# Mixed Mamba and mixture-of-experts layer in raw Bass: ordering of the scan, the h_ring reads and the carry copies across the eight chunks

A Trainium2 kernel in raw Bass, reviewed for correctness before it was run.

## The reference

~~~python
import numpy as np
import jax
import jax.numpy as jnp
def _softmax(x, axis=-1):
    return jax.nn.softmax(x, axis=axis)
def _gelu(x):
    return jax.nn.gelu(x, approximate=True)
def _silu(x):
    return jax.nn.silu(x)
def _sigmoid(x):
    return jax.nn.sigmoid(x)
def _layernorm(x, axis=-1, eps=1e-05):
    m = jnp.mean(x, axis=axis, keepdims=True)
    v = jnp.var(x, axis=axis, keepdims=True)
    return (x - m) / jnp.sqrt(v + eps)
def _scatter_add(tgt, idx, src, axis=0):
    return tgt.at[idx].add(src)
def _segment_sum(src, seg, n):
    return jax.ops.segment_sum(src, seg, n)
kernel_name = 'mk_prb_d1_jaxref_r8_3d02a6'
def setup_inputs(seed: int=0):
    np.random.seed(seed)
    _w = jnp.asarray
    def _L0_attn_setup():
        import jax, jax.numpy as jnp
        import numpy as np
        D_MODEL = 128
        D_STATE = 16
        EXPAND = 2
        D_INNER = EXPAND * D_MODEL
        BATCH = 8
        SEQ = 256
        def _linear_init(key, fan_in, shape):
            bound = 1.0 / np.sqrt(fan_in)
            return jax.random.uniform(key, shape, jnp.float32, -bound, bound)
        def _silu(v):
            return v * jax.nn.sigmoid(v)
        key = jax.random.key(seed)
        ks = jax.random.split(key, 9)
        x = jax.random.normal(ks[0], (BATCH, SEQ, D_MODEL), jnp.float32)
        W_in = _linear_init(ks[1], D_MODEL, (D_MODEL, 2 * D_INNER))
        b_in = _linear_init(ks[2], D_MODEL, (2 * D_INNER,))
        W_x = _linear_init(ks[3], D_INNER, (D_INNER, 2 * D_STATE))
        b_x = _linear_init(ks[4], D_INNER, (2 * D_STATE,))
        W_dt = _linear_init(ks[5], D_INNER, (D_INNER, D_INNER))
        b_dt = _linear_init(ks[6], D_INNER, (D_INNER,))
        W_out = _linear_init(ks[7], D_INNER, (D_INNER, D_MODEL))
        b_out = _linear_init(ks[8], D_INNER, (D_MODEL,))
        A = jnp.tile(jnp.arange(1, D_STATE + 1, dtype=jnp.float32), (D_INNER, 1))
        A_log = jnp.log(A)
        D_param = jnp.ones((D_INNER,), jnp.float32)
        return dict(x=x, W_in=W_in, b_in=b_in, W_x=W_x, b_x=b_x, W_dt=W_dt, b_dt=b_dt, W_out=W_out, b_out=b_out, A_log=A_log, D_param=D_param)
    _L0_attn_in = _L0_attn_setup()
    def _L0_ffn_setup():
        import jax, jax.numpy as jnp
        import numpy as np
        BEST_K = 2
        def _expert(xf, w1, w3, w2):
            return jax.nn.silu(xf @ w1) * (xf @ w3) @ w2
        key = jax.random.key(seed)
        ks = jax.random.split(key, 9)
        E, S_sh, D, H = (8, 2, 128, 64)
        B, S = (2, 256)
        w = lambda k, shape: jax.random.normal(k, shape, dtype=jnp.float32) * 0.02
        return {'x': jax.random.normal(ks[0], (B, S, D), dtype=jnp.float32), 'router_w': w(ks[1], (D, E)), 'router_b': jnp.zeros((E,), dtype=jnp.float32), 'routed_w1': w(ks[2], (E, D, H)), 'routed_w3': w(ks[3], (E, D, H)), 'routed_w2': w(ks[4], (E, H, D)), 'shared_w1': w(ks[5], (S_sh, D, H)), 'shared_w3': w(ks[6], (S_sh, D, H)), 'shared_w2': w(ks[7], (S_sh, H, D))}
    _L0_ffn_in = _L0_ffn_setup()
    _d = {'L0_attn_x': _L0_attn_in['x'], 'L0_attn_W_in': _L0_attn_in['W_in'], 'L0_attn_b_in': _L0_attn_in['b_in'], 'L0_attn_W_x': _L0_attn_in['W_x'], 'L0_attn_b_x': _L0_attn_in['b_x'], 'L0_attn_W_dt': _L0_attn_in['W_dt'], 'L0_attn_b_dt': _L0_attn_in['b_dt'], 'L0_attn_W_out': _L0_attn_in['W_out'], 'L0_attn_b_out': _L0_attn_in['b_out'], 'L0_attn_A_log': _L0_attn_in['A_log'], 'L0_attn_D_param': _L0_attn_in['D_param'], 'L0_ffn_router_w': _L0_ffn_in['router_w'], 'L0_ffn_router_b': _L0_ffn_in['router_b'], 'L0_ffn_routed_w1': _L0_ffn_in['routed_w1'], 'L0_ffn_routed_w3': _L0_ffn_in['routed_w3'], 'L0_ffn_routed_w2': _L0_ffn_in['routed_w2'], 'L0_ffn_shared_w1': _L0_ffn_in['shared_w1'], 'L0_ffn_shared_w3': _L0_ffn_in['shared_w3'], 'L0_ffn_shared_w2': _L0_ffn_in['shared_w2']}
    _x0 = _d['L0_attn_x']
    _d['L0_attn_x'] = jax.random.normal(jax.random.fold_in(jax.random.key(seed), 1), (2, 2048, 128), dtype=_x0.dtype)
    del _x0
    return _d
def reference(L0_attn_x, L0_attn_W_in, L0_attn_b_in, L0_attn_W_x, L0_attn_b_x, L0_attn_W_dt, L0_attn_b_dt, L0_attn_W_out, L0_attn_b_out, L0_attn_A_log, L0_attn_D_param, L0_ffn_router_w, L0_ffn_router_b, L0_ffn_routed_w1, L0_ffn_routed_w3, L0_ffn_routed_w2, L0_ffn_shared_w1, L0_ffn_shared_w3, L0_ffn_shared_w2):
    def _L0_attn_ref(x, W_in, b_in, W_x, b_x, W_dt, b_dt, W_out, b_out, A_log, D_param):
        import jax, jax.numpy as jnp
        import numpy as np
        D_MODEL = 128
        D_STATE = 16
        EXPAND = 2
        D_INNER = EXPAND * D_MODEL
        BATCH = 8
        SEQ = 256
        def _linear_init(key, fan_in, shape):
            bound = 1.0 / np.sqrt(fan_in)
            return jax.random.uniform(key, shape, jnp.float32, -bound, bound)
        def _silu(v):
            return v * jax.nn.sigmoid(v)
        xz = x @ W_in + b_in
        x_proj, z = jnp.split(xz, 2, axis=-1)
        u = _silu(x_proj)
        A = -jnp.exp(A_log)
        x_dbl = u @ W_x + b_x
        Bm, Cm = jnp.split(x_dbl, 2, axis=-1)
        dt = jax.nn.softplus(u @ W_dt + b_dt)
        uT = jnp.swapaxes(u, 0, 1)
        dtT = jnp.swapaxes(dt, 0, 1)
        BT = jnp.swapaxes(Bm, 0, 1)
        CT = jnp.swapaxes(Cm, 0, 1)
        def step(h, inp):
            u_t, dt_t, B_t, C_t = inp
            dA = jnp.exp(dt_t[..., None] * A)
            h = h * dA + (dt_t * u_t)[..., None] * B_t[:, None, :]
            y_t = jnp.einsum('bds,bs->bd', h, C_t) + D_param * u_t
            return (h, y_t)
        h0 = jnp.zeros((x.shape[0], D_INNER, D_STATE), x.dtype)
        _, yT = jax.lax.scan(step, h0, (uT, dtT, BT, CT))
        y = jnp.swapaxes(yT, 0, 1)
        y = y * _silu(z)
        return y @ W_out + b_out
    def _L0_ffn_ref(x, router_w, router_b, routed_w1, routed_w3, routed_w2, shared_w1, shared_w3, shared_w2):
        import jax, jax.numpy as jnp
        import numpy as np
        BEST_K = 2
        def _expert(xf, w1, w3, w2):
            return jax.nn.silu(xf @ w1) * (xf @ w3) @ w2
        B, S, D = x.shape
        T = B * S
        xf = x.reshape(T, D)
        logits = xf @ router_w + router_b
        topk_vals, topk_idx = jax.lax.top_k(logits, BEST_K)
        sparse = jnp.full_like(logits, -jnp.inf)
        sparse = sparse.at[jnp.arange(T)[:, None], topk_idx].set(topk_vals)
        gates = jax.nn.softmax(sparse, axis=-1)
        routed = jax.vmap(_expert, in_axes=(None, 0, 0, 0))(xf, routed_w1, routed_w3, routed_w2)
        routed_out = jnp.einsum('etd,te->td', routed, gates)
        shared_out = jax.vmap(_expert, in_axes=(None, 0, 0, 0))(xf, shared_w1, shared_w3, shared_w2).sum(axis=0)
        return (routed_out + shared_out).reshape(B, S, D)
    x = L0_attn_x
    xn = _layernorm(x, axis=-1)
    x = x + _L0_attn_ref(xn, L0_attn_W_in, L0_attn_b_in, L0_attn_W_x, L0_attn_b_x, L0_attn_W_dt, L0_attn_b_dt, L0_attn_W_out, L0_attn_b_out, L0_attn_A_log, L0_attn_D_param) + _L0_ffn_ref(xn, L0_ffn_router_w, L0_ffn_router_b, L0_ffn_routed_w1, L0_ffn_routed_w3, L0_ffn_routed_w2, L0_ffn_shared_w1, L0_ffn_shared_w3, L0_ffn_shared_w2)
    return x
_drawn_inputs = setup_inputs
def setup_inputs(seed=0):
    import zlib
    import numpy as np
    out = dict(_drawn_inputs(seed))
    spreads = {'L0_attn_D_param': (1.0, 0.6), 'L0_ffn_router_b': (0.0, 0.8)}
    factors = {'L0_attn_b_in': 7.048,
     'L0_attn_W_x': 8.0,
     'L0_attn_b_x': 8.0,
     'L0_attn_W_dt': 8.0,
     'L0_attn_b_dt': 8.0,
     'L0_attn_A_log': 8.0,
     'L0_ffn_router_w': 8.0,
     'L0_ffn_routed_w1': 8.0,
     'L0_ffn_routed_w3': 8.0,
     'L0_ffn_routed_w2': 8.0,
     'L0_ffn_shared_w1': 8.0,
     'L0_ffn_shared_w3': 8.0,
     'L0_ffn_shared_w2': 8.0,
     'L0_attn_b_out': 7.206}
    for name, (base, spread) in spreads.items():
        noise = np.random.default_rng([zlib.crc32(name.encode()), seed]).standard_normal(out[name].shape)
        drawn = base * np.exp(spread * noise) if base else spread * noise
        out[name] = jnp.asarray(drawn.astype(out[name].dtype))
    for name, factor in factors.items():
        out[name] = (out[name] * factor).astype(out[name].dtype)
    return out
~~~

## The kernel before

This version failed with a data race:

~~~text
RaceCondition: Single-core race (core 0)
WRITE(h_ring) without proper synchronization with prior op READ(h_ring) which is DVE instruction #110, but this WRITE is only synchronized with DVE instructions through #109.
Prior Instruction I-1970 : DVE TensorScalarPtr wait:S[scanned]>=16 out=[dt.float32@carry_set:[[32, 128], [16, 2], [1, 8]]] in=[dt.float32@h_ring_set+511:[[8192, 128], [512, 16]], dt.float32@keep_set+1:[[16, 128], [1, 1]], dt.float32@keep_set+9:[[16, 128], [1, 1]]] op0=AluOpType.max reverse0=False op1=AluOpType.min reverse1=False apply_transpose=False is_tensor_scalar_addr=False is_scalar_tensor_tensor=False is_tensor_tensor_scan=False negate_second_output=False  update:S[carry_ready]++1
Current Instruction I-1975 : DVE TensorScalarPtr wait:S[decay_ready]>=17 out=[dt.float32@h_ring_set:[[8192, 128], [1, 512]]] in=[dt.float32@decay_ps_set:[[1024, 128], [1, 512]], dt.float32@carry_set+8:[[32, 128], [1, 1]], dt.float32@bx_dve_set:[[2048, 128], [1, 512]]] op0=AluOpType.mult reverse0=False op1=AluOpType.add reverse1=False apply_transpose=False is_tensor_scalar_addr=False is_scalar_tensor_tensor=True is_tensor_tensor_scan=True negate_second_output=False  update:S[scanned]++1
~~~

~~~python
import concourse.bass as bass
from concourse import mybir
from contextlib import ExitStack
F32 = mybir.dt.float32
BF16 = mybir.dt.bfloat16
U32 = mybir.dt.uint32
ALU = mybir.AluOpType
ACT = mybir.ActivationFunctionType
EXP_LN_SET = "natural_log_exp_and_others"
P = 128
BATCH, SEQ, D = 2, 2048, 128
INNER, STATES = 256, 16
KD = INNER // P
EXPERTS, SHARED, H = 8, 2, 64
EPT = P // H
RT = EXPERTS // EPT
ET = (EXPERTS + SHARED) // EPT
CHUNK = 512
NT = CHUNK // P
CHUNKS = BATCH * SEQ // CHUNK
CPB = SEQ // CHUNK
PARTS = 3
BC = 2 * STATES
SPREAD = PARTS * (BC + EXPERTS)
EPS = 1e-5
BIG = 3.4028234e38
POOL_B = [s for s in range(STATES) if s % 2 == 1]
DVE_B = [s for s in range(STATES) if s not in POOL_B]
assert 0 in DVE_B and len(POOL_B) % 2 == 0 and len(DVE_B) % 2 == 0
C_RING, Y_RING, BX_RING, H_RING = 4, 4, 2, 8
N_FIRST, N_WEIGHTS, N_SMALL = 5, 6, 10 + 2 * PARTS
ACT_STEPS, DVE_STEPS = 2 * 5, 2 * 6
S_STATS, S_NORM, S_Y = 0, 1, 2
S_PE = {"T": 2, "R": 3, "Z0": 3, "Z1": 4, "Z2": 4, "Z3": 5, "A0": 5, "A1": 6, "A2": 6, "A3": 7, "A4": 7,
        "O": 8, "X": 9, "D0": 10, "D1": 11, "M0": 11, "M1": 12, "M2": 12, "M3": 13, "M4": 14}
S_SILU, S_PART_2, S_RESID, S_DTU = 8, 10, 4, 13
JOBS = list(S_PE)
GATE_SLOTS = {j: S_PE[f"M{j}"] for j in range(RT)}
class Chunk:
    def __init__(self, k, turn=None):
        self.k, self.turn = k, turn
    def __add__(self, d):
        return Chunk(self.k + d, self.turn)
    def count(self, per, more):
        v = per * self.k + more
        return v if self.turn is None else self.turn * (2 * per) + v
    @property
    def index(self):
        return self.count(1, 0)
    @property
    def parity(self):
        return self.k % 2
def wait(eng, sem, chunk, per, more):
    if per * chunk.k + more > 0:
        eng.wait_ge(sem, chunk.count(per, more))
    else:
        assert chunk.turn is None
class Chain:
    def __init__(self, eng, sem):
        self.eng, self.sem, self.n, self.turn, self.per, self.base = eng, sem, 0, None, 0, 0
    def then_wait(self, ins):
        ins.then_inc(self.sem, 1)
        self.n += 1
        v = self.n
        self.eng.wait_ge(self.sem, v if self.turn is None else self.turn * self.per + v)
    def enter(self, turn, per):
        self.turn, self.per, self.base = turn, per, self.n
    def leave(self, turns):
        assert self.n - self.base == self.per, (self.n - self.base, self.per)
        self.n = self.base + turns * self.per
        self.turn = None
def spread_jobs(slot):
    jobs = []
    two, one = slot + 2, slot + 1
    if two % STATES in POOL_B:
        jobs.append(("B", two % STATES, two // STATES))
    if one % STATES in DVE_B:
        jobs.append(("B", one % STATES, one // STATES))
    jobs.append(("C", one % STATES, one // STATES))
    jobs += [("G", j, 1) for j in range(RT) if GATE_SLOTS[j] == slot]
    return jobs
B_ORDER = sorted(range(STATES), key=lambda s: (s - 2, 0) if s in POOL_B else (s - 1, 1))
SPREADS = [(slot, job) for slot in range(STATES) for job in spread_jobs(slot)]
START_SPREADS = [("G", j, 1) for j in range(RT)] + [job for job in spread_jobs(STATES - 1)]
assert [j for j in START_SPREADS[RT:]] == [job for _, job in SPREADS[-len(START_SPREADS) + RT:]]
assert len(SPREADS) % 2 == 0
def spread_bank(kind, which, ahead, start=False):
    if start:
        i = START_SPREADS.index((kind, which, ahead))
        return i % 2, START_SPREADS[i - 2] if i >= 2 else None
    jobs = [job for _, job in SPREADS]
    i = jobs.index((kind, which, ahead))
    before = jobs[i - 2] if i >= 2 else jobs[i - 2][:2] + (jobs[i - 2][2] - 1,)
    return (len(START_SPREADS) + i) % 2, before
def bank_of_spread(kind, which, ahead):
    return spread_bank(kind, which, ahead)[0]
def jobs_of(n):
    return [j for j in JOBS if j != "O" or n.k >= 2 or n.turn is not None]
def job_bank(n, job):
    jobs = jobs_of(n)
    first = len(JOBS) - 1
    base = 0 if n.k == 0 else first if n.k == 1 and n.turn is None else 2 * first + len(JOBS) * (n.k - 2)
    return (base + jobs.index(job)) % 2
def mixed_layer_program(nc, x, W_in, b_in, W_x, b_x, W_dt, b_dt, W_out, b_out, A_log, D_param,
                        router_w, router_b, routed_w1, routed_w3, routed_w2,
                        shared_w1, shared_w3, shared_w2, ident_c, selector_c, part_mask_c, iota_c, keep_c, out):
    x_v = x.rearrange("b s d -> (b s) d").rearrange("(c n p) d -> c p n d", n=NT, p=P)
    out_v = out.rearrange("b s d -> (b s) d").rearrange("(c n p) d -> c p n d", n=NT, p=P)
    ctx = ExitStack()
    with ctx:
        def sb(name, shape, dt=F32):
            return ctx.enter_context(nc.sbuf_tensor(name, shape, dt))
        def pb(name, shape):
            return ctx.enter_context(nc.psum_tensor(name, shape, F32))
        def sem(name):
            return ctx.enter_context(nc.semaphore(name))
        w_in = sb("w_in", [P, 2 * INNER])
        w_x3 = sb("w_x3", [P, KD, PARTS * BC])
        w_dt = sb("w_dt", [P, KD, INNER])
        w_out = sb("w_out", [P, KD, D])
        w_r = sb("w_r", [P, EXPERTS])
        w1 = sb("w1", [P, EXPERTS + SHARED, H])
        w3 = sb("w3", [P, EXPERTS + SHARED, H])
        w2 = sb("w2", [P, ET, D])
        bias_in = sb("bias_in", [P, 2 * KD])
        bias_x3 = sb("bias_x3", [SPREAD, 1])
        bias_dt = sb("bias_dt", [P, KD])
        bias_out = sb("bias_out", [P, D])
        bias_r = sb("bias_r", [P, EXPERTS])
        d_par = sb("d_par", [P, KD])
        a_log = sb("a_log", [P, KD, STATES])
        a_neg = sb("a_neg", [P, KD, STATES])
        ident = sb("ident", [P, P])
        selector = sb("selector", [SPREAD, BC + RT, P], BF16)
        part_mask = sb("part_mask", [SPREAD, 2])
        iota = sb("iota", [P, EXPERTS])
        keep = sb("keep", [P, 2, CHUNKS])
        minus_half = sb("minus_half", [P, NT])
        eps = sb("eps", [P, NT])
        seat = sb("seat", [P, 1])
        x_t = sb("x_t", [P, 2, NT, D])
        x_res = sb("x_res", [P, NT, D])
        stats = sb("stats", [P, NT, 6])
        mean_var = sb("mean_var", [P, NT, 2])
        var_eps = sb("var_eps", [P, NT])
        rstd = sb("rstd", [P, NT])
        xn = sb("xn", [P, NT, D])
        xn_t = sb("xn_t", [P, CHUNK])
        logits = sb("logits", [P, NT, EXPERTS])
        top = sb("top", [P, NT, 8])
        top_at = sb("top_at", [P, NT, 8], U32)
        top_f = sb("top_f", [P, NT, 2])
        diff = sb("diff", [P, NT])
        ratio = sb("ratio", [P, NT])
        total = sb("total", [P, NT])
        gate_1 = sb("gate_1", [P, NT])
        gate_2 = sb("gate_2", [P, NT])
        pick_1 = sb("pick_1", [P, NT, EXPERTS])
        pick_2 = sb("pick_2", [P, NT, EXPERTS])
        gates3 = sb("gates3", [P, NT, PARTS, EXPERTS])
        xz = sb("xz", [P, 2, 2 * KD, CHUNK])
        up = sb("up", [P, ET, CHUNK])
        hid = sb("hid", [P, 2, ET, CHUNK])
        part = sb("part", [SPREAD, CHUNK], BF16)
        parts = sb("parts", [SPREAD, 2, CHUNK], BF16)
        soft = sb("soft", [P, KD, CHUNK])
        dt = sb("dt", [P, 2, KD, CHUNK])
        dtu = sb("dtu", [P, 2, KD, CHUNK])
        yz = sb("yz", [P, KD, CHUNK])
        out_sb = sb("out_sb", [P, NT, D])
        carry = sb("carry", [P, KD, STATES])
        h_ring = sb("h_ring", [P, KD, H_RING, CHUNK])
        bx_dve = sb("bx_dve", [P, BX_RING, KD, CHUNK])
        bx_pool = sb("bx_pool", [P, BX_RING, KD, CHUNK])
        b_sb = sb("b_sb", [P, BX_RING, CHUNK])
        c_sb = sb("c_sb", [P, C_RING, CHUNK])
        hc = sb("hc", [P, Y_RING, KD, CHUNK])
        y_ps = pb("y_ps", [P, KD, CHUNK])
        decay_ps = pb("decay_ps", [P, KD, CHUNK])
        spread_ps = [pb(f"spread_ps{i}", [P, CHUNK]) for i in range(2)]
        job_ps = [pb(f"job_ps{i}", [P, CHUNK]) for i in range(2)]
        s_first = sem("first_loads")
        s_weights = sem("weights_loaded")
        s_small = sem("small_loaded")
        s_x = [sem("x_even_loaded"), sem("x_odd_loaded")]
        s_res = sem("residual_loaded")
        s_half = sem("minus_half_set")
        s_nobias = sem("gates_bias_zeroed")
        s_aexp = sem("a_exp_done")
        s_a = sem("a_ready")
        s_stats = sem("stats_ready")
        s_vareps = sem("var_eps_ready")
        s_rstd = sem("rstd_ready")
        s_xn = sem("xn_ready")
        s_T = sem("transposed")
        s_xnT = sem("xn_t_ready")
        s_R = sem("logits_done")
        s_logits = sem("logits_read")
        s_diff = sem("diff_ready")
        s_ratio = sem("ratio_ready")
        s_gates = sem("gates_ready")
        s_Z = sem("in_proj_done")
        s_xz = sem("in_proj_read")
        s_A = sem("w1_done")
        s_up = sem("w1_read")
        s_silu = sem("silu_done")
        s_upsilu = sem("up_silu_done")
        s_X = sem("x_dbl_done")
        s_p1 = sem("part1_ready")
        s_r1 = sem("rest1_ready")
        s_p2 = sem("part2_ready")
        s_parts = sem("parts_ready")
        s_D = sem("dt_proj_done")
        s_soft = sem("softplus_ready")
        s_dt = sem("dt_ready")
        s_dtu = sem("dtu_ready")
        s_M = sem("w3_done")
        s_hid = sem("hid_ungated")
        s_gated = sem("hid_gated")
        s_Bps = sem("b_spread")
        s_Cps = sem("c_spread")
        s_Gps = sem("gate_spread")
        s_Bsb = sem("b_copied")
        s_Csb = sem("c_copied")
        s_bxd = sem("bx_by_dve")
        s_bxp = sem("bx_by_pool")
        s_decay = sem("decay_ready")
        s_scan = sem("scanned")
        s_carry = sem("carry_ready")
        s_hc = sem("hc_ready")
        s_sum = sem("summed")
        s_skip = sem("skip_added")
        s_yz = sem("yz_ready")
        s_O = sem("out_proj_done")
        s_resid = sem("residual_biased")
        s_out = sem("out_added")
        s_sent = sem("out_sent")
        s_dve = sem("dve_step")
        s_act = sem("act_step")
        block = ctx.enter_context(nc.Block())
        def turns(eng, per_chunk, run, chain=None, per=0, pairs=(CHUNKS - 2) // 2):
            with eng.Fori(0, pairs) as t:
                if chain:
                    chain.enter(t, per)
                run(Chunk(1, t))
                run(Chunk(2, t))
                if chain:
                    chain.leave(pairs)
        @block.sync
        def _(sp):
            def load_x(c):
                wait(sp, s_xn, c, 1, -1)
                sp.dma_start(x_t[:, c.parity], x_v[c.index]).then_inc(s_x[c.parity], 16)
            def chunk_io(c, x_ahead=True):
                if x_ahead:
                    load_x(c + 2)
                if c.k >= 1:
                    wait(sp, s_out, c, 1, 0)
                    sp.dma_start(out_v[(c + -1).index], out_sb[:]).then_inc(s_sent, 16)
                    wait(sp, s_sent, c, 16, 0)
                sp.dma_start(x_res[:], x_v[c.index]).then_inc(s_res, 16)
            load_x(Chunk(0))
            sp.dma_start(ident[:], ident_c).then_inc(s_first, 16)
            sp.dma_start(w_r[:], router_w).then_inc(s_first, 16)
            sp.dma_start(w_in[:], W_in).then_inc(s_first, 16)
            load_x(Chunk(1))
            sp.dma_start(w1[:, 0:EXPERTS, :], routed_w1.rearrange("e d h -> d e h")).then_inc(s_first, 16)
            sp.dma_start(w1[:, EXPERTS:, :], shared_w1.rearrange("e d h -> d e h")).then_inc(s_first, 16)
            sp.dma_start(w_dt[:], W_dt.rearrange("(k p) n -> p k n", p=P)).then_inc(s_weights, 16)
            sp.dma_start(w3[:, 0:EXPERTS, :], routed_w3.rearrange("e d h -> d e h")).then_inc(s_weights, 16)
            sp.dma_start(w3[:, EXPERTS:, :], shared_w3.rearrange("e d h -> d e h")).then_inc(s_weights, 16)
            sp.dma_start(w_out[:], W_out.rearrange("(k p) n -> p k n", p=P)).then_inc(s_weights, 16)
            sp.dma_start(w2[:, 0:RT, :], routed_w2.rearrange("(j e) h d -> (e h) j d", e=EPT)).then_inc(s_weights, 16)
            sp.dma_start(w2[:, RT, :], shared_w2.rearrange("e h d -> (e h) d")).then_inc(s_weights, 16)
            chunk_io(Chunk(0))
            turns(sp, 1, chunk_io, pairs=2)
            chunk_io(Chunk(5))
            for k in (CHUNKS - 2, CHUNKS - 1):
                chunk_io(Chunk(k), x_ahead=False)
            sp.wait_ge(s_out, CHUNKS)
            sp.dma_start(out_v[CHUNKS - 1], out_sb[:]).then_inc(s_sent, 16)
            sp.wait_ge(s_sent, 16 * CHUNKS)
        @block.gpsimd
        def _(pool):
            def bias_rows(n):
                c = n + -2
                wait(pool, s_res, c, 16, 16)
                pool.tensor_tensor(x_res[:], x_res[:], bias_out[:].unsqueeze(1).to_broadcast([P, NT, D]),
                                   ALU.add).then_inc(s_resid, 1)
            def front(n, slot):
                if slot == S_STATS:
                    wait(pool, s_stats, n, 1, 1)
                    pool.tensor_tensor(var_eps[:], mean_var[:, :, 1], eps[:], ALU.add).then_inc(s_vareps, 1)
                    wait(pool, s_vareps, n, 1, 1)
                    pool.tensor_tensor(rstd[:], var_eps[:], minus_half[:], ALU.pow).then_inc(s_rstd, 1)
                if slot == S_DTU:
                    wait(pool, s_dt, n, KD, KD)
                    pool.tensor_tensor(dtu[:, n.parity], dt[:, n.parity], xz[:, n.parity, 0:KD],
                                       ALU.mult).then_inc(s_dtu, 1)
            def bx(c, s):
                k = POOL_B.index(s)
                if s == POOL_B[0]:
                    wait(pool, s_dtu, c, 1, 1)
                wait(pool, s_Bsb, c, len(POOL_B), k + 1)
                if k >= BX_RING:
                    wait(pool, s_scan, c, KD * STATES, KD * (POOL_B[k - BX_RING] + 1))
                else:
                    wait(pool, s_scan, c + -1, KD * STATES, KD * (POOL_B[k - BX_RING] + 1))
                pool.tensor_tensor(bx_pool[:, k % BX_RING], dtu[:, c.parity],
                                   b_sb[:, k % BX_RING].unsqueeze(1).to_broadcast([P, KD, CHUNK]),
                                   ALU.mult).then_inc(s_bxp, 1)
            def h_times_c(c, s):
                wait(pool, s_Csb, c, STATES, s + 1)
                wait(pool, s_scan, c, KD * STATES, KD * (s + 1))
                wait(pool, s_sum, c, STATES, s + 1 - Y_RING)
                pool.tensor_tensor(hc[:, s % Y_RING], h_ring[:, :, s % H_RING],
                                   c_sb[:, s % C_RING].unsqueeze(1).to_broadcast([P, KD, CHUNK]),
                                   ALU.mult).then_inc(s_hc, 1)
            def main(c, last=False):
                for slot in range(STATES):
                    two = slot + 2
                    if two % STATES in POOL_B and not (last and two >= STATES):
                        bx(c + two // STATES, two % STATES)
                    if not last:
                        front(c + 1, slot)
                    if slot == S_RESID and (c.k >= 1):
                        bias_rows(c + 1)
                    h_times_c(c, slot)
            pool.memset(minus_half[:], -0.5).then_inc(s_half, 1)
            pool.memset(eps[:], EPS).then_inc(s_half, 1)
            pool.wait_ge(s_half, 2)
            front(Chunk(0), S_STATS)
            front(Chunk(0), S_DTU)
            if 1 in POOL_B:
                bx(Chunk(0), 1)
            pool.wait_ge(s_small, 16 * N_SMALL)
            main(Chunk(0))
            turns(pool, 1, main)
            main(Chunk(CHUNKS - 1), last=True)
            bias_rows(Chunk(CHUNKS + 1))
        @block.scalar
        def _(act):
            chain = Chain(act, s_act)
            def front_job(n, job):
                ps = job_ps[job_bank(n, job)] if job in jobs_of(n) else None
                if job == "T":
                    wait(act, s_T, n, 1, 1)
                    nc.scalar.copy(xn_t[:], ps[:]).then_inc(s_xnT, 1)
                if job[0] == "Z":
                    m = int(job[1])
                    if m == 0:
                        wait(act, s_yz, n + -2, KD, KD)
                    wait(act, s_Z, n, 2 * KD, m + 1)
                    nc.scalar.activation(xz[:, n.parity, m], ps[:], ACT.Identity,
                                         bias=bias_in[:, m:m + 1]).then_inc(s_xz, 1)
                if job[0] == "A":
                    j = int(job[1])
                    wait(act, s_A, n, ET, j + 1)
                    nc.scalar.copy(up[:, j], ps[:]).then_inc(s_up, 1)
                if job == "X":
                    wait(act, s_X, n, 1, 1)
                    chain.then_wait(nc.scalar.activation(ps[0:SPREAD, :], ps[0:SPREAD, :], ACT.Identity,
                                                         bias=bias_x3[:, 0:1]))
                    nc.scalar.copy(part[:], ps[0:SPREAD, :]).then_inc(s_p1, 1)
                if job[0] == "D":
                    k = int(job[1])
                    wait(act, s_D, n, KD, k + 1)
                    chain.then_wait(nc.scalar.activation(soft[:, k], ps[:], ACT.Abs, bias=bias_dt[:, k:k + 1]))
                    nc.scalar.activation(ps[:], ps[:], ACT.Relu, bias=bias_dt[:, k:k + 1])
                    chain.then_wait(nc.scalar.activation(soft[:, k], soft[:, k], ACT.Exp, scale=-1.0))
                    nc.scalar.activation(soft[:, k], soft[:, k], ACT.Ln, bias=1.0).then_inc(s_soft, 1)
            def second_part(n):
                ps = job_ps[job_bank(n, "X")]
                wait(act, s_r1, n, 1, 1)
                nc.scalar.copy(part[:], ps[0:SPREAD, :]).then_inc(s_p2, 1)
            def silus(n):
                wait(act, s_xz, n, 2 * KD, 2 * KD)
                nc.scalar.activation(xz[:, n.parity], xz[:, n.parity], ACT.Silu).then_inc(s_silu, 1)
                wait(act, s_up, n, ET, ET)
                nc.scalar.activation(up[:], up[:], ACT.Silu).then_inc(s_upsilu, 1)
                nc.scalar.preload_act_table_set(EXP_LN_SET)
            def gate_ratio(n):
                wait(act, s_diff, n, 1, 1)
                nc.scalar.activation(ratio[:], diff[:], ACT.Exp).then_inc(s_ratio, 1)
            def front(n, slot):
                if slot == S_PART_2:
                    second_part(n)
                for job in JOBS:
                    if S_PE[job] == slot and job in ("T", "X") or S_PE[job] == slot and job[0] in "ZAD":
                        front_job(n, job)
                if slot == S_PE["R"] + 2:
                    gate_ratio(n)
                if slot == S_SILU:
                    silus(n)
            def decay(c, s):
                for k in range(KD):
                    if s == 0:
                        wait(act, s_dt, c, KD, k + 1)
                    wait(act, s_scan, c, KD * STATES, KD * (s - 1) + k + 1)
                    nc.scalar.activation(decay_ps[:, k], dt[:, c.parity, k], ACT.Exp,
                                         scale=a_neg[:, k, s:s + 1]).then_inc(s_decay, 1)
            def copy_c(c, s):
                wait(act, s_Cps, c, STATES, s + 1)
                wait(act, s_hc, c, STATES, s + 1 - C_RING)
                nc.scalar.copy(c_sb[:, s % C_RING], spread_ps[bank_of_spread("C", s, int(s == 0))][:]
                               ).then_inc(s_Csb, 1)
            def copy_b(c, s):
                k = POOL_B.index(s)
                wait(act, s_Bps, c, STATES, B_ORDER.index(s) + 1)
                wait(act, s_bxp, c, len(POOL_B), k + 1 - BX_RING)
                nc.scalar.copy(b_sb[:, k % BX_RING], spread_ps[bank_of_spread("B", s, int(s < 2))][:]
                               ).then_inc(s_Bsb, 1)
            def main(c, last=False):
                for slot in range(STATES):
                    one, two = slot + 1, slot + 2
                    if not (last and one >= STATES):
                        decay(c + one // STATES, one % STATES)
                    if two % STATES in POOL_B and not (last and two >= STATES):
                        copy_b(c + two // STATES, two % STATES)
                    if not (last and one >= STATES):
                        copy_c(c + one // STATES, one % STATES)
                    if not last:
                        front(c + 1, slot)
            small = [
                (a_log[:], A_log.rearrange("(k p) s -> p k s", p=P)),
                (bias_in[:], b_in),
                (bias_dt[:], b_dt),
                (d_par[:], D_param),
                (bias_out[:], b_out.rearrange("(a d) -> a d", a=1).to_broadcast([P, D])),
                (bias_r[:], router_b.rearrange("(a d) -> a d", a=1).to_broadcast([P, EXPERTS])),
                (selector[:], selector_c), (part_mask[:], part_mask_c), (iota[:], iota_c), (keep[:], keep_c),
            ]
            small += [(w_x3[:, :, q * BC:(q + 1) * BC], W_x.rearrange("(k p) n -> p k n", p=P)) for q in range(PARTS)]
            small += [(bias_x3[q * BC:(q + 1) * BC, :], b_x.rearrange("(n a) -> n a", a=1)) for q in range(PARTS)]
            assert len(small) == N_SMALL
            for dst, src in small:
                act.dma_start(dst, src).then_inc(s_small, 16)
            nc.scalar.preload_act_table_set(EXP_LN_SET)
            act.wait_ge(s_small, 16 * N_SMALL)
            act.wait_ge(s_nobias, 1)
            nc.scalar.activation(a_neg[:], a_log[:], ACT.Exp).then_inc(s_aexp, 1)
            for slot in range(STATES):
                front(Chunk(0), slot)
            act.wait_ge(s_a, 1)
            decay(Chunk(0), 0)
            if 1 in POOL_B:
                copy_b(Chunk(0), 1)
            copy_c(Chunk(0), 0)
            main(Chunk(0))
            turns(act, 1, main, chain, ACT_STEPS)
            main(Chunk(CHUNKS - 1), last=True)
        @block.vector
        def _(dve):
            chain = Chain(dve, s_dve)
            V = nc.vector
            def wide(ap):
                return ap.unsqueeze(2).to_broadcast([P, NT, EXPERTS])
            def norm_stats(n):
                if n.turn is None:
                    dve.wait_ge(s_x[n.parity], 16 * (n.k // 2 + 1))
                else:
                    dve.wait_ge(s_x[n.parity], n.turn * 16 + 16 * (n.k // 2 + 1))
                for t in range(NT):
                    ins = V.bn_stats(stats[:, t], x_t[:, n.parity, t])
                chain.then_wait(ins)
                V.memset(seat[:], 0.0)
                for t in range(NT):
                    ins = V.bn_aggr(mean_var[:, t], stats[:, t])
                ins.then_inc(s_stats, 1)
            def norm_apply(n):
                wait(dve, s_rstd, n, 1, 1)
                for t in range(NT):
                    ins = V.tensor_scalar(xn[:, t], x_t[:, n.parity, t], mean_var[:, t, 0:1], rstd[:, t:t + 1],
                                          ALU.subtract, ALU.mult)
                ins.then_inc(s_xn, 1)
            def route_top(n):
                ps = job_ps[job_bank(n, "R")]
                wait(dve, s_R, n, 1, 1)
                V.tensor_tensor(logits[:], ps[:, 0:NT * EXPERTS].rearrange("p (t e) -> p t e", t=NT),
                                bias_r[:].unsqueeze(1).to_broadcast([P, NT, EXPERTS]), ALU.add).then_inc(s_logits, 1)
                wait(dve, s_logits, n, 1, 1)
                V.memset(seat[:], 0.0)
                for t in range(NT):
                    ins = V.max(top[:, t], logits[:, t])
                chain.then_wait(ins)
                V.memset(seat[:], 0.0)
                for t in range(NT):
                    V.max_index(top_at[:, t], top[:, t], logits[:, t])
                V.tensor_tensor(diff[:], top[:, :, 1], top[:, :, 0], ALU.subtract).then_inc(s_diff, 1)
            def route_gates(n):
                wait(dve, s_ratio, n, 1, 1)
                V.tensor_copy(top_f[:], top_at[:, :, 0:2])
                chain.then_wait(V.tensor_scalar(total[:], ratio[:], 1.0, None, ALU.add))
                chain.then_wait(V.reciprocal(gate_1[:], total[:]))
                V.tensor_tensor(pick_1[:], iota[:].unsqueeze(1).to_broadcast([P, NT, EXPERTS]),
                                wide(top_f[:, :, 0]), ALU.is_equal)
                V.tensor_tensor(gate_2[:], ratio[:], gate_1[:], ALU.mult)
                chain.then_wait(V.tensor_tensor(pick_2[:], iota[:].unsqueeze(1).to_broadcast([P, NT, EXPERTS]),
                                                wide(top_f[:, :, 1]), ALU.is_equal))
                V.tensor_tensor(pick_1[:], pick_1[:], wide(gate_1[:]), ALU.mult)
                chain.then_wait(V.tensor_tensor(pick_2[:], pick_2[:], wide(gate_2[:]), ALU.mult))
                for q in range(PARTS):
                    ins = V.tensor_tensor(gates3[:, :, q], pick_1[:], pick_2[:], ALU.add)
                ins.then_inc(s_gates, 1)
            def take_part_1(n):
                ps = job_ps[job_bank(n, "X")]
                wait(dve, s_p1, n, 1, 1)
                V.scalar_tensor_tensor(ps[0:SPREAD, :], part[:], part_mask[:, 0:1], ps[0:SPREAD, :],
                                       ALU.mult, ALU.add).then_inc(s_r1, 1)
            def take_part_2(n):
                ps = job_ps[job_bank(n, "X")]
                wait(dve, s_p2, n, 1, 1)
                V.scalar_tensor_tensor(parts[:, n.parity], part[:], part_mask[:, 1:2], ps[0:SPREAD, :],
                                       ALU.mult, ALU.add).then_inc(s_parts, 1)
            def softplus_sum(n, k):
                wait(dve, s_soft, n, KD, k + 1)
                V.tensor_tensor(dt[:, n.parity, k], job_ps[job_bank(n, f"D{k}")][:], soft[:, k],
                                ALU.add).then_inc(s_dt, 1)
            def hidden(n, j):
                if j == 0:
                    wait(dve, s_upsilu, n, 1, 1)
                    wait(dve, s_O, n, 1, -1)
                wait(dve, s_M, n, ET, j + 1)
                V.tensor_tensor(hid[:, n.parity, j], job_ps[job_bank(n, f"M{j}")][:], up[:, j], ALU.mult).then_inc(s_hid, 1)
                if j < RT:
                    wait(dve, s_Gps, n, RT, j + 1)
                    wait(dve, s_hid, n, ET, j + 1)
                    V.tensor_tensor(hid[:, n.parity, j], spread_ps[gate_bank(n, j)][:], hid[:, n.parity, j],
                                    ALU.mult).then_inc(s_gated, 1)
            def gate_bank(n, j):
                start = n.k == 0
                return spread_bank("G", j, 1, start)[0]
            def front(n, slot):
                if slot == S_STATS:
                    norm_stats(n)
                if slot == S_NORM:
                    norm_apply(n)
                if slot == S_PE["R"] + 1:
                    route_top(n)
                if slot == S_PE["R"] + 2:
                    route_gates(n)
                if slot == S_PE["X"]:
                    take_part_1(n)
                if slot == S_PART_2:
                    take_part_2(n)
                for k in range(KD):
                    if slot == S_PE[f"D{k}"] + 1:
                        softplus_sum(n, k)
                for j in range(ET):
                    if slot == S_PE[f"M{j}"]:
                        hidden(n, j)
            def bx(c, s):
                k = DVE_B.index(s)
                if k == 0:
                    wait(dve, s_dtu, c, 1, 1)
                wait(dve, s_Bps, c, STATES, B_ORDER.index(s) + 1)
                ps = spread_ps[bank_of_spread("B", s, int(s == 0))]
                V.tensor_tensor(bx_dve[:, k % BX_RING], ps[:].unsqueeze(1).to_broadcast([P, KD, CHUNK]),
                                dtu[:, c.parity], ALU.mult).then_inc(s_bxd, 1)
            def scan(c, s):
                pool_made = s in POOL_B
                k = (POOL_B if pool_made else DVE_B).index(s)
                if pool_made:
                    wait(dve, s_bxp, c, len(POOL_B), k + 1)
                else:
                    wait(dve, s_bxd, c, len(DVE_B), k + 1)
                src = (bx_pool if pool_made else bx_dve)[:, k % BX_RING]
                if s % H_RING == 0:
                    if c.k == 0:
                        dve.wait_ge(s_carry, 1)
                    else:
                        wait(dve, s_carry, c, STATES // H_RING, s // H_RING)
                wait(dve, s_hc, c, STATES, s + 1 - H_RING)
                for d in range(KD):
                    wait(dve, s_decay, c, KD * STATES, KD * s + d + 1)
                    V.tensor_tensor_scan(h_ring[:, d, s % H_RING], decay_ps[:, d], src[:, d], carry[:, d, s:s + 1],
                                         ALU.mult, ALU.add).then_inc(s_scan, 1)
            def keep_carry(c, s):
                wait(dve, s_scan, c, KD * STATES, KD * (s + 1))
                following = (c + 1).index
                V.tensor_scalar(carry[:, :, s + 1 - H_RING:s + 1], h_ring[:, :, :, CHUNK - 1],
                                keep[:, 0, bass.ds(following, 1)], keep[:, 1, bass.ds(following, 1)],
                                ALU.max, ALU.min).then_inc(s_carry, 1)
            def finish_y(c):
                wait(dve, s_sum, c, STATES, STATES)
                for k in range(KD):
                    V.scalar_tensor_tensor(y_ps[:, k], xz[:, c.parity, k], d_par[:, k:k + 1], y_ps[:, k],
                                           ALU.mult, ALU.add).then_inc(s_skip, 1)
                for k in range(KD):
                    wait(dve, s_skip, c, KD, k + 1)
                    V.tensor_tensor(yz[:, k], y_ps[:, k], xz[:, c.parity, KD + k], ALU.mult).then_inc(s_yz, 1)
            def add_residual(c, ps):
                wait(dve, s_O, c, 1, 1)
                wait(dve, s_resid, c, 1, 1)
                V.tensor_tensor(out_sb[:].rearrange("p t d -> p (t d)"), ps[:],
                                x_res[:].rearrange("p t d -> p (t d)"), ALU.add).then_inc(s_out, 1)
            def main(c, last=False):
                for slot in range(STATES):
                    one = slot + 1
                    if one % STATES in DVE_B and not (last and one >= STATES):
                        bx(c + one // STATES, one % STATES)
                    scan(c, slot)
                    if (slot + 1) % H_RING == 0 and not last:
                        keep_carry(c, slot)
                    if not last:
                        front(c + 1, slot)
                    if c.k >= 1:
                        if slot == S_Y:
                            finish_y(c + -1)
                        if slot == S_PE["O"]:
                            add_residual(c + -1, job_ps[job_bank(c + 1, "O")])
            V.memset(bias_x3[PARTS * BC:SPREAD, :], 0.0).then_inc(s_nobias, 1)
            V.memset(carry[:], 0.0).then_inc(s_carry, 1)
            norm_stats(Chunk(0))
            norm_apply(Chunk(0))
            dve.wait_ge(s_small, 16 * N_SMALL)
            dve.wait_ge(s_aexp, 1)
            V.tensor_scalar(a_neg[:], a_neg[:], -1.0, None, ALU.mult).then_inc(s_a, 1)
            for slot in range(S_NORM + 1, STATES):
                front(Chunk(0), slot)
            bx(Chunk(0), 0)
            main(Chunk(0))
            turns(dve, 1, main, chain, DVE_STEPS)
            main(Chunk(CHUNKS - 1), last=True)
            finish_y(Chunk(CHUNKS - 1))
            add_residual(Chunk(CHUNKS - 1), job_ps[0])
        @block.tensor
        def _(pe):
            mm = nc.tensor.matmul
            def job_read(n, job):
                j = int(job[1]) if len(job) > 1 else 0
                sem_, per, more = {
                    "T": (s_xnT, 1, 1), "R": (s_logits, 1, 1), "Z": (s_xz, 2 * KD, j + 1), "A": (s_up, ET, j + 1),
                    "O": (s_out, 1, -1), "X": (s_parts, 1, 1), "D": (s_dt, KD, j + 1), "M": (s_hid, ET, j + 1),
                }[job[0]]
                wait(pe, sem_, n, per, more)
            def bank_for(n, job):
                jobs = jobs_of(n)
                i = jobs.index(job)
                if i >= 2:
                    job_read(n, jobs[i - 2])
                elif n.k >= 1:
                    job_read(n + -1, JOBS[i - 2])
                return job_ps[job_bank(n, job)]
            def project_out(c, ps):
                wait(pe, s_gated, c, RT, RT)
                wait(pe, s_hid, c, ET, ET)
                wait(pe, s_yz, c, KD, KD)
                for t in range(NT):
                    rows = slice(t * P, (t + 1) * P)
                    for j in range(ET):
                        mm(ps[:, rows], hid[:, c.parity, j, rows], w2[:, j], start=(j == 0), stop=False)
                    for k in range(KD):
                        ins = mm(ps[:, rows], yz[:, k, rows], w_out[:, k], start=False, stop=(k == KD - 1))
                ins.then_inc(s_O, 1)
            def front_job(n, job):
                ps = bank_for(n, job)
                u = xz[:, n.parity]
                if job == "T":
                    wait(pe, s_xn, n, 1, 1)
                    for t in range(NT):
                        ins = nc.tensor.transpose(ps[:, t * P:(t + 1) * P], xn[:, t], ident[:])
                    ins.then_inc(s_T, 1)
                if job == "R":
                    wait(pe, s_xnT, n, 1, 1)
                    for t in range(NT):
                        ins = mm(ps[:, t * EXPERTS:(t + 1) * EXPERTS], xn_t[:, t * P:(t + 1) * P], w_r[:],
                                 start=True, stop=True)
                    ins.then_inc(s_R, 1)
                if job[0] == "Z":
                    m = int(job[1])
                    mm(ps[:], w_in[:, m * P:(m + 1) * P], xn_t[:], start=True, stop=True).then_inc(s_Z, 1)
                if job[0] == "A":
                    j = int(job[1])
                    mm(ps[:], w1[:, EPT * j:EPT * (j + 1)], xn_t[:], start=True, stop=True).then_inc(s_A, 1)
                if job == "O":
                    project_out(n + -2, ps)
                if job == "X":
                    wait(pe, s_silu, n, 1, 1)
                    wait(pe, s_gates, n, 1, 1)
                    for k in range(KD):
                        mm(ps[0:PARTS * BC, :], w_x3[:, k], u[:, k], start=(k == 0), stop=(k == KD - 1))
                    for t in range(NT):
                        ins = mm(ps[PARTS * BC:SPREAD, t * P:(t + 1) * P],
                                 gates3[:, t].rearrange("p q e -> p (q e)"), ident[:], start=True, stop=True)
                    ins.then_inc(s_X, 1)
                if job[0] == "D":
                    m = int(job[1])
                    for k in range(KD):
                        ins = mm(ps[:], w_dt[:, k, m * P:(m + 1) * P], u[:, k], start=(k == 0), stop=(k == KD - 1))
                    ins.then_inc(s_D, 1)
                if job[0] == "M":
                    j = int(job[1])
                    mm(ps[:], w3[:, EPT * j:EPT * (j + 1)], xn_t[:], start=True, stop=True).then_inc(s_M, 1)
            def spread(c, kind, which, ahead, start=False):
                bank, before = spread_bank(kind, which, ahead, start)
                if before is not None:
                    k, w, a = before
                    owner = c + a
                    if k == "B" and w in POOL_B:
                        wait(pe, s_Bsb, owner, len(POOL_B), POOL_B.index(w) + 1)
                    elif k == "B":
                        wait(pe, s_bxd, owner, len(DVE_B), DVE_B.index(w) + 1)
                    elif k == "C":
                        wait(pe, s_Csb, owner, STATES, w + 1)
                    else:
                        wait(pe, s_gated, owner, RT, w + 1)
                n = c + ahead
                if kind == "G":
                    wait(pe, s_parts, n, 1, 1)
                row = {"B": which, "C": STATES + which, "G": BC + which}[kind]
                done = {"B": s_Bps, "C": s_Cps, "G": s_Gps}[kind]
                mm(spread_ps[bank][:], selector[:, row], parts[:, n.parity], start=True, stop=True).then_inc(done, 1)
            def sum_states(c, s):
                wait(pe, s_hc, c, STATES, s + 1)
                if s == 0:
                    wait(pe, s_yz, c, KD, 0)
                for d in range(KD):
                    ins = mm(y_ps[:, d], ident[:], hc[:, s % Y_RING, d], start=(s == 0), stop=(s == STATES - 1))
                ins.then_inc(s_sum, 1)
            def main(c, last=False):
                for slot in range(STATES):
                    for kind, which, ahead in spread_jobs(slot):
                        if not (last and ahead):
                            spread(c, kind, which, ahead)
                    back = slot - 2
                    if back >= 0:
                        sum_states(c, back)
                    elif c.k >= 1:
                        sum_states(c + -1, back + STATES)
                    if not last:
                        for job in jobs_of(c + 1):
                            if S_PE[job] == slot:
                                front_job(c + 1, job)
                    elif slot == S_PE["O"]:
                        wait(pe, s_hid, c, ET, ET)
                        project_out(c + -1, job_ps[job_bank(c + 1, "O")])
            pe.wait_ge(s_first, 16 * N_FIRST)
            for job in jobs_of(Chunk(0)):
                if job == "X":
                    pe.wait_ge(s_weights, 16 * N_WEIGHTS)
                    pe.wait_ge(s_small, 16 * N_SMALL)
                if job[0] == "M" and int(job[1]) < RT:
                    spread(Chunk(-1), "G", int(job[1]), 1, start=True)
                front_job(Chunk(0), job)
            for kind, which, ahead in START_SPREADS[RT:]:
                spread(Chunk(-1), kind, which, ahead, start=True)
            main(Chunk(0))
            turns(pe, 1, main)
            main(Chunk(CHUNKS - 1), last=True)
            for s in (STATES - 2, STATES - 1):
                sum_states(Chunk(CHUNKS - 1), s)
            pe.wait_ge(s_out, CHUNKS - 1)
            project_out(Chunk(CHUNKS - 1), job_ps[0])
_INS = ["L0_attn_x", "L0_attn_W_in", "L0_attn_b_in", "L0_attn_W_x", "L0_attn_b_x", "L0_attn_W_dt", "L0_attn_b_dt",
        "L0_attn_W_out", "L0_attn_b_out", "L0_attn_A_log", "L0_attn_D_param", "L0_ffn_router_w", "L0_ffn_router_b",
        "L0_ffn_routed_w1", "L0_ffn_routed_w3", "L0_ffn_routed_w2", "L0_ffn_shared_w1", "L0_ffn_shared_w3",
        "L0_ffn_shared_w2"]
def _constants(np):
    import ml_dtypes
    sel = np.zeros((SPREAD, BC + RT, P), ml_dtypes.bfloat16)
    mask = np.zeros((SPREAD, 2), np.float32)
    for q in range(PARTS):
        for i in range(BC):
            sel[q * BC + i, i, :] = 1
        for e in range(EXPERTS):
            j, half = e // EPT, e % EPT
            sel[PARTS * BC + q * EXPERTS + e, BC + j, half * H:(half + 1) * H] = 1
        for rows in (slice(q * BC, (q + 1) * BC), slice(PARTS * BC + q * EXPERTS, PARTS * BC + (q + 1) * EXPERTS)):
            mask[rows, 0] = -1.0 if q >= 1 else 0.0
            mask[rows, 1] = -1.0 if q >= 2 else 0.0
    keep = np.zeros((P, 2, CHUNKS), np.float32)
    for c in range(CHUNKS):
        if c % CPB:
            keep[:, 0, c], keep[:, 1, c] = -BIG, BIG
    iota = np.tile(np.arange(EXPERTS, dtype=np.float32), (P, 1))
    return [("ident", np.eye(P, dtype=np.float32)), ("selector", sel), ("part_mask", mask), ("iota", iota),
            ("keep", keep)]
def kernel(**inputs):
    import numpy as _np
    import concourse.bacc as _bacc
    from concourse.bass_utils import run_bass_kernel_spmd as _run
    nc = _bacc.Bacc("TRN2", target_bir_lowering=False, num_devices=1)
    arrays, args = {}, []
    data = {n: _np.asarray(inputs[n]) for n in _INS}
    for n in ("L0_attn_b_in", "L0_attn_b_dt", "L0_attn_D_param"):
        data[n] = data[n].reshape(-1, P).T
    for name, a in list(data.items()) + _constants(_np):
        a = _np.ascontiguousarray(a)
        arrays[f"in_{name}_dram"] = a
        args.append(nc.dram_tensor(f"in_{name}_dram", a.shape, mybir.dt.from_np(a.dtype), kind="ExternalInput").ap())
    args.append(nc.dram_tensor("out_dram", (BATCH, SEQ, D), F32, kind="ExternalOutput").ap())
    mixed_layer_program(nc, *args)
    r = _run(nc, [arrays], core_ids=[0])
    return r.results[0]["out_dram"]
~~~

## The change

The kernel runs a selective scan and a routed and shared expert layer over eight chunks of 512 tokens. Five engines work in sixteen slots per chunk while the front work of the next chunk runs ahead. The change makes each scan that starts a new lap of `h_ring` wait for the `keep_carry` that read the previous lap, counting the initial carry memset as one increment. The final chunk keeps no carry, so a `last` flag lowers the wait for its second lap.

~~~diff
--- before.py
+++ after.py
@@ -556,21 +556,18 @@
                 wait(dve, s_Bps, c, STATES, B_ORDER.index(s) + 1)
                 ps = spread_ps[bank_of_spread("B", s, int(s == 0))]
                 V.tensor_tensor(bx_dve[:, k % BX_RING], ps[:].unsqueeze(1).to_broadcast([P, KD, CHUNK]),
                                 dtu[:, c.parity], ALU.mult).then_inc(s_bxd, 1)
-            def scan(c, s):
+            def scan(c, s, last):
                 pool_made = s in POOL_B
                 k = (POOL_B if pool_made else DVE_B).index(s)
                 if pool_made:
                     wait(dve, s_bxp, c, len(POOL_B), k + 1)
                 else:
                     wait(dve, s_bxd, c, len(DVE_B), k + 1)
                 src = (bx_pool if pool_made else bx_dve)[:, k % BX_RING]
                 if s % H_RING == 0:
-                    if c.k == 0:
-                        dve.wait_ge(s_carry, 1)
-                    else:
-                        wait(dve, s_carry, c, STATES // H_RING, s // H_RING)
+                    wait(dve, s_carry, c, STATES // H_RING, 1 + (0 if last else s // H_RING))
                 wait(dve, s_hc, c, STATES, s + 1 - H_RING)
                 for d in range(KD):
                     wait(dve, s_decay, c, KD * STATES, KD * s + d + 1)
                     V.tensor_tensor_scan(h_ring[:, d, s % H_RING], decay_ps[:, d], src[:, d], carry[:, d, s:s + 1],
@@ -598,9 +595,9 @@
                 for slot in range(STATES):
                     one = slot + 1
                     if one % STATES in DVE_B and not (last and one >= STATES):
                         bx(c + one // STATES, one % STATES)
-                    scan(c, slot)
+                    scan(c, slot, last)
                     if (slot + 1) % H_RING == 0 and not last:
                         keep_carry(c, slot)
                     if not last:
                         front(c + 1, slot)
~~~

## The check

The check is the build for the chip, then a run in the instruction-level simulator with its race detector on. The run must end, and the outputs must be finite and agree with the reference within bounds. The ways it can end:

A. it passes
B. a data race: two accesses to the same memory (SBUF, PSUM or DRAM) that nothing orders, a PSUM bank conflict among them
C. a semaphore race: a wait that different increments can meet, or an increment or clear that is not ordered with a wait and can change what the wait sees
D. deadlock or hang: instructions wait on each other for ever, whether the build finds the cycle, the simulator stops, or the run times out
E. NaN or inf turns up in an output or on the way
F. wrong values: finite, but they differ from the reference by more than the check allows
G. a read of memory that was never written or still holds another tile's data, or an access out of bounds
H. the build refuses the kernel: no space, an operand or instruction that the hardware rules do not allow, or a check of the builder such as low-precision accumulation
I. the chip stops the program with an error

## The review, before the run

**Changed wait, `s_carry`.** The memset gives 1, and each chunk except the last adds two, at slots 7 and 15.
- `scan(c, 0)` needs 1 + 2c, and the new line asks for 2c + 1.
- `scan(c, 8)` needs `keep_carry(c, 7)`, which is 2c + 2, and the line asks for that.
- In chunk 7 the total is 1 + 14 = 15, and both laps ask for 15 because of `0 if last`.
- In the loop, `turn * 4 + 2k + more` gives the same values.

The reported race is closed. The same wait orders the reads of `carry` behind their writes. `keep_carry` waits on `s_scan` before it reads the ring and overwrites `carry`.

**Other same-engine hazards on DVE.** The Trainium skill's VectorE page says the DRAIN after each DVE op does not make a same-engine read-after-write safe, so each dependent access here is checked for a wait.
- `bx_dve` (ring of 2): `bx(c, s)` overwrites what `scan(c, s-4)` read. `scan(c, s-2)` waited on a decay that waited for `scan(c, s-3)`. Safe.
- `stats`, `mean_var`, `top`, `pick_1`, `gates3`: covered by `s_rstd`, `s_R`, `s_ratio`, the chain and `s_p1`. The chain steps match, 6 on DVE and 5 on ACT per chunk.
- `hid`: `wait(dve, s_O, n, 1, -1)` covers the projection of chunk n-2. `yz`: `add_residual` waited on `s_O`.

**Cross-engine buffers.**
- `b_sb`, `c_sb`, `hc` and `bx_pool` each wait for the consumer one ring back.
- `xz` waits on `s_yz` of n-2. `dt` and `dtu` are covered through `s_soft` and `s_dt`. `part` and `parts` are covered through `s_X`.
- `x_res` and `out_sb` are serialised by `s_out`, `s_sent`, `s_res` and `s_resid`.

**PSUM.** The two tensors and two pairs fill eight banks. `job_bank` runs 19, 19, then 20 jobs per chunk, so its parity stays consistent. `decay_ps` and `y_ps` are guarded by bank. Each group in a shared bank finishes before the next `start`.

**`spread_ps` and the last chunk.** This place deserves the least trust. The end of the spread list, from slot 11 on, is:

B13, B12, C12, G0 | C13, G1, G2 | B15, B14, C14, G3 | C15 | B1', B0', C0'

Each spread waits for the consumer of the entry two places earlier. In the last chunk, `if not (last and ahead)` skips G0 to G3, because they belong to a next chunk. `spread_bank` still indexes the full list.

For `("B", 15, 0)` it therefore returns `before = ("G", 1, 1)`. `owner = c + a` becomes Chunk(8), and `wait(pe, s_gated, owner, RT, w + 1)` asks for 4·8 + 2 = 34. B14 would ask for 35 because of G2.

`s_gated` is raised only in `hidden`, for `j < RT`. The prologue does n = 0, and `front(c + 1, slot)` under `if not last` does n = 1 to 7. The total is 8·4 = 32, so 34 is never reached.

PE stops at slot 13 of chunk 7. ACT `copy_b` and DVE `bx` then wait on `s_Bps` for B15 and B14. Pool waits on `s_Bsb`, and SP waits on `s_out >= 8`. No other path raises `s_gated`.

The old version stopped in chunk 0, so its run says nothing about this slot. Slots 8 to 15 of chunks 0 to 6 were followed for an earlier cycle or race. The X, D, M and G hand-offs all find their producers in an equal or earlier slot.

**Numerics.** Softplus uses |x| and relu. Decay is the exp of a non-positive number. `keep` zeroes the carry at the batch boundary by max and min. Nothing suspect appears, but no output is complete before the stop.

Chances: A 3, B 5, C 1, D 88, E 1, F 1, G 0.5, H 0.3, I 0.2.

Forecast: D

## The result

The version deadlocked.

~~~text
DeadlockException: Deadlock detected!
simulate(): machine quiescent with 43 timeline(s) still parked — deadlock:
  core 0 I-138: parked on SemWait { wait: SyncWait { sync_type: semaphore, id: 155, ant_name: Some("out_added"), wait_mode: sem_ge_imm, wait_value: Some(8), wait_reg: None }, receive_overhead_ns: 0 }
  core 0 I-1769: parked on SemWait { wait: SyncWait { sync_type: semaphore, id: 147, ant_name: Some("scanned"), wait_mode: sem_ge_imm, wait_value: Some(251), wait_reg: None }, receive_overhead_ns: 8 }
  core 0 I-1771: parked on DeviceAcquire { device: Engine { engine: Activation, component: WAIT_STAGE }, role: OTHER, parts: DeviceParts { mask: 65535, mode: 0 } }
  core 0 I-1773: parked on DeviceAcquire { device: Engine { engine: Activation, component: WAIT_STAGE }, role: OTHER, parts: DeviceParts { mask: 65535, mode: 0 } }
  core 0 I-2944: parked on SemWait { wait: SyncWait { sync_type: semaphore, id: 139, ant_name: Some("b_spread"), wait_mode: sem_ge_imm, wait_value: Some(128), wait_reg: None }, receive_overhead_ns: 7 }
  core 0 I-2947: parked on DeviceAcquire { device: Engine { engine: DVE, component: WAIT_STAGE }, role: OTHER, parts: DeviceParts { mask: 65535, mode: 0 } }
  core 0 I-3954: parked on DeviceAcquire { device: Engine { engine: PE, component: WAIT_STAGE }, role: OTHER, parts: DeviceParts { mask: 65535, mode: 0 } }
  core 0 I-3954: parked on SemWait { wait: SyncWait { sync_type: semaphore, id: 138, ant_name: Some("hid_gated"), wait_mode: sem_ge_imm, wait_value: Some(34), wait_reg: None }, receive_overhead_ns: 29 }
  core 0 I-3956: parked on DeviceAcquire { device: Engine { engine: PE, component: WAIT_STAGE }, role: OTHER, parts: DeviceParts { mask: 65535, mode: 0 } }
  core 0 I-3958: parked on DeviceAcquire { device: Engine { engine: PE, component: WAIT_STAGE }, role: OTHER, parts: DeviceParts { mask: 65535, mode: 0 } }
  core 0 I-3960: parked on DeviceAcquire { device: Engine { engine: PE, component: WAIT_STAGE }, role: OTHER, parts: DeviceParts { mask: 65535, mode: 0 } }
  core 0 I-3961: parked on DeviceAcquire { device: Engine { engine: PE, component: WAIT_STAGE }, role: OTHER, parts: DeviceParts { mask: 65535, mode: 0 } }
  core 0 I-3963: parked on DeviceAcquire { device: Engine { engine: PE, component: WAIT_STAGE }, role: OTHER, parts: DeviceParts { mask: 65535, mode: 0 } }
  core 0 I-3965: parked on DeviceAcquire { device: Engine { engine: PE, component: WAIT_STAGE }, role: OTHER, parts: DeviceParts { mask: 65535, mode: 0 } }
[cut]
~~~

## The repair

A later version passed the same check. Against the failing version:

~~~diff
--- before.py
+++ after.py
@@ -84,13 +84,16 @@
 START_SPREADS = [("G", j, 1) for j in range(RT)] + [job for job in spread_jobs(STATES - 1)]
 assert [j for j in START_SPREADS[RT:]] == [job for _, job in SPREADS[-len(START_SPREADS) + RT:]]
 assert len(SPREADS) % 2 == 0
-def spread_bank(kind, which, ahead, start=False):
+def spread_bank(kind, which, ahead, start=False, last=False):
     if start:
         i = START_SPREADS.index((kind, which, ahead))
         return i % 2, START_SPREADS[i - 2] if i >= 2 else None
     jobs = [job for _, job in SPREADS]
     i = jobs.index((kind, which, ahead))
-    before = jobs[i - 2] if i >= 2 else jobs[i - 2][:2] + (jobs[i - 2][2] - 1,)
+    b = i - 2
+    while last and b >= 0 and jobs[b][2]:
+        b -= 2
+    before = jobs[b] if b >= 0 else jobs[b][:2] + (jobs[b][2] - 1,)
     return (len(START_SPREADS) + i) % 2, before
 def bank_of_spread(kind, which, ahead):
     return spread_bank(kind, which, ahead)[0]
@@ -689,8 +692,8 @@
                 if job[0] == "M":
                     j = int(job[1])
                     mm(ps[:], w3[:, EPT * j:EPT * (j + 1)], xn_t[:], start=True, stop=True).then_inc(s_M, 1)
-            def spread(c, kind, which, ahead, start=False):
-                bank, before = spread_bank(kind, which, ahead, start)
+            def spread(c, kind, which, ahead, start=False, last=False):
+                bank, before = spread_bank(kind, which, ahead, start, last)
                 if before is not None:
                     k, w, a = before
                     owner = c + a
@@ -719,7 +722,7 @@
                 for slot in range(STATES):
                     for kind, which, ahead in spread_jobs(slot):
                         if not (last and ahead):
-                            spread(c, kind, which, ahead)
+                            spread(c, kind, which, ahead, last=last)
                     back = slot - 2
                     if back >= 0:
                         sum_states(c, back)
~~~

## Which parts matter

Each of these was run through the same check:

- only the part of the repair at lines 87 to 87 (from `def spread_bank(kind, which, ahead, start=False):`) of the failing version: deadlocked, as before
- the repair without its part at lines 93 to 93 (from `before = jobs[i - 2] if i >= 2 else jobs[i - 2][:2] + (jobs[i - 2][2] `) of the failing version: deadlocked, as before
- the repair without its part at lines 722 to 722 (from `spread(c, kind, which, ahead)`) of the failing version: deadlocked, as before

## Why

**The fault.** In the last chunk, PE waits for an increment that no instruction makes. The lines are `if not (last and ahead):` in PE's `main`, and `before = jobs[i - 2] if i >= 2 else ...` in `spread_bank`. The first skips every spread that belongs to a next chunk. The second still names skipped spreads as the previous user of a bank.

From slot 11 on, the spread list is B13, B12, C12, G0; C13, G1, G2; B15, B14, C14, G3; C15; B1', B0', C0'. Two places before B15 stands G1, with `ahead` 1, and two before B14 stands G2. In chunk 7 `owner = c + a` is chunk 8. The line `wait(pe, s_gated, owner, RT, w + 1)` then asks for 4·8 + 2 = 34 before B15, and would ask for 35 before B14.

Only `hidden` raises `s_gated`, for `j < RT`. It runs for chunk 0 in the prologue and for chunks 1 to 7 through `front(c + 1, slot)`, so it raises `s_gated` 8·4 = 32 times. The tool shows PE parked on `hid_gated` with `wait_value: Some(34)`.

**The other waiters, in code order, slot 13 of chunk 7.**
- PE issues B15, then B14. It stands before B15.
- DVE runs `bx(c, 14)`, then `scan(c, 13)`. Its wait on `b_spread` is 7·16 + 16 = 128, which is B14, so it waits for PE.
- ACT runs `decay(c, 14)`, then `copy_b(c, 15)`. Its wait on `scanned` is 224 + 27 = 251, which is the first half of `scan(c, 13)`, so it waits for DVE.
- SP waits for `out_added` 8, the last output.

This is not a circle of waits. Every chain ends at PE, whose wait has no producer.

**The change under review has no part in it.** DVE reached slot 13 of chunk 7, so it had passed every rewritten `s_carry` wait. The faulty lines stand in the earlier version too. That version stopped with its race at `decay_ready` 17, which is slot 8 of chunk 0, long before this point.

**The repair.** With `last` set, the new loop `while last and b >= 0 and jobs[b][2]:` steps back two places at a time past spreads that were not issued.
- B15 steps over G1 and G0 to B12, and waits for `s_bxd` at 7·8 + 7 = 63, raised in DVE's slot 11.
- B14 steps over G2 to C13, and waits for `s_Csb` at 7·16 + 14 = 126, raised in ACT's slot 12.

Steps of two keep the bank, so each wait now names the last real reader of that bank. The guard is retargeted, not dropped, so this is a cure.

The runs of parts agree. The signature at line 87 alone deadlocks, and so does the repair without line 93 or without line 722. In each of these `last` is either never passed as true or never used. The hunk at lines 692–693 only carries `last` through `spread`. Leaving it out was not run, but the call at 722 could not pass `last` without it. `bank_of_spread` needs no change, because the returned bank is the same.

**Not settled.** The tool's list is cut. Pool does not appear in it, though the code puts it before `bx(c, 15)`. Whether the earlier version would have stopped here with its race ignored is not run.

## On a chip

The chip would hang too: `hid_gated` never passes 32, so PE would wait for 34 until the execute timed out. This rests on the code's counts and on the Trainium skill's page "Debugging Trainium Hangs", which lists unsatisfiable semaphore waits as a cause of kernel hangs; no chip run is shown.

## The review in hindsight

The review was right, and it named the exact wait. The deciding step was to expand the end of the spread list and evaluate `before` for B15 under `last`: owner chunk 8, demand 34, against a counted total of 32 for `s_gated`. It also declined to take the earlier run as proof, noting that the old version stopped in chunk 0.

One detail of the stall is wrong. It says "ACT `copy_b` and DVE `bx` then wait on `s_Bps` for B15 and B14." DVE does, at 128. ACT stands earlier, in `decay(c, 14)`, which precedes `copy_b` in the slot. It is parked on `scanned` 251, because `scan(c, 13)` comes after `bx(c, 14)` on DVE. Reading the order of calls inside ACT's and DVE's `main` would have shown this. The forecast does not depend on it.

## What to carry to other kernels

When a last iteration skips some jobs, look at every table that derives a wait from "the job before this one": it must skip the same jobs, or it may wait for work that never happens. Compare the highest value any wait asks of a semaphore with the total its producers can raise over the whole program, the peeled last trip included. A run that stopped early on another fault says nothing about how the code after that point runs, so recount the untouched tail when the first fault is fixed.
